# A change to a kernel

A Trainium2 kernel in raw Bass. Each change is traced through the code before it is run; then its result is given, and at the end why.

## The inputs

From the reference program:

~~~python
kernel_name = 'mk_seq_postln_d1_jaxref_r4_10acc4'
_drawn_inputs = setup_inputs
def setup_inputs(seed: int=0):
    np.random.seed(seed)
    _w = jnp.asarray
    def _L0_attn_setup():
        import jax, jax.numpy as jnp
        import numpy as np
        D_MODEL = 256
        D_STATE = 16
        D_CONV = 4
        EXPAND = 2
        D_INNER = EXPAND * D_MODEL
        DT_RANK = D_MODEL // 16
        BATCH = 4
        SEQ = 512
        key = jax.random.key(seed)
        ks = jax.random.split(key, 9)
        s = lambda k, shape, sc: jax.random.normal(k, shape, jnp.float32) * sc
        x = s(ks[0], (BATCH, SEQ, D_MODEL), 1.0)
        W_in = s(ks[1], (2 * D_INNER, D_MODEL), D_MODEL ** (-0.5))
        conv_w = s(ks[2], (D_INNER, D_CONV), D_CONV ** (-0.5))
        conv_b = s(ks[3], (D_INNER,), 0.02)
        W_xproj = s(ks[4], (DT_RANK + 2 * D_STATE, D_INNER), D_INNER ** (-0.5))
        W_dt = s(ks[5], (D_INNER, DT_RANK), DT_RANK ** (-0.5))
        b_dt = jax.random.uniform(ks[6], (D_INNER,), jnp.float32, -4.0, -1.0)
        A_log = jnp.log(jnp.tile(jnp.arange(1, D_STATE + 1, dtype=jnp.float32), (D_INNER, 1)))
        D_skip = jnp.ones((D_INNER,), jnp.float32)
        W_out = s(ks[7], (D_MODEL, D_INNER), D_INNER ** (-0.5))
        return dict(x=x, W_in=W_in, conv_w=conv_w, conv_b=conv_b, W_xproj=W_xproj, W_dt=W_dt, b_dt=b_dt, A_log=A_log, D_skip=D_skip, W_out=W_out)
    _L0_attn_in = _L0_attn_setup()
    def _L0_ffn_setup():
        import jax, jax.numpy as jnp
        import numpy as np
        DIM = 256
        HIDDEN = 768
        SCALE = 1.0 / 127.0
        def _dequant(w_int, dtype):
            return w_int.astype(dtype) * jnp.asarray(SCALE, dtype)
        key = jax.random.key(seed)
        k_x, k_g, k_u, k_d = jax.random.split(key, 4)
        x = jax.random.normal(k_x, (4, 512, DIM), dtype=jnp.float32)
        w_gate = jax.random.randint(k_g, (HIDDEN, DIM), -127, 128, dtype=jnp.int32)
        w_up = jax.random.randint(k_u, (HIDDEN, DIM), -127, 128, dtype=jnp.int32)
        w_down = jax.random.randint(k_d, (DIM, HIDDEN), -127, 128, dtype=jnp.int32)
        return {'x': x, 'w_gate': w_gate, 'w_up': w_up, 'w_down': w_down}
    _L0_ffn_in = _L0_ffn_setup()
    _d = {'L0_attn_x': _L0_attn_in['x'], 'L0_attn_W_in': _L0_attn_in['W_in'], 'L0_attn_conv_w': _L0_attn_in['conv_w'], 'L0_attn_conv_b': _L0_attn_in['conv_b'], 'L0_attn_W_xproj': _L0_attn_in['W_xproj'], 'L0_attn_W_dt': _L0_attn_in['W_dt'], 'L0_attn_b_dt': _L0_attn_in['b_dt'], 'L0_attn_A_log': _L0_attn_in['A_log'], 'L0_attn_D_skip': _L0_attn_in['D_skip'], 'L0_attn_W_out': _L0_attn_in['W_out'], 'L0_ffn_w_gate': _L0_ffn_in['w_gate'], 'L0_ffn_w_up': _L0_ffn_in['w_up'], 'L0_ffn_w_down': _L0_ffn_in['w_down']}
    _x0 = _d['L0_attn_x']
    _d['L0_attn_x'] = jax.random.normal(jax.random.fold_in(jax.random.key(seed), 1), (8, 1024, 256), dtype=_x0.dtype)
    del _x0
    return _d
def setup_inputs(seed=0):
    import zlib
    import numpy as np
    out = dict(_drawn_inputs(seed))
    spreads = {'L0_attn_D_skip': (1.0, 0.2)}
    factors = {'L0_attn_conv_b': 4.852}
    for name, (base, spread) in spreads.items():
        noise = np.random.default_rng([zlib.crc32(name.encode()), seed]).standard_normal(out[name].shape)
        drawn = base * np.exp(spread * noise) if base else spread * noise
        out[name] = jnp.asarray(drawn.astype(out[name].dtype))
    for name, factor in factors.items():
        out[name] = (out[name] * factor).astype(out[name].dtype)
    return out
~~~

## The kernel

This version passes the check below. Parts that the changes do not touch are left out, as marked.

~~~python
from contextlib import ExitStack
import concourse.bass as bass
from concourse import mybir
P = 128
T = 512
TB = T // P
TS = 32
DM = 256
DI = 512
CB = DI // P
N = 16
R = 16
KW = 4
HD = 768
HB = HD // P
DH = DM // P
EPS = 1e-5
QUADS = CB * N // 4
STEPS = CB * N
EXP_LN_SET = "natural_log_exp_and_others"
ALU = mybir.AluOpType
ACT = mybir.ActivationFunctionType
F32 = mybir.dt.float32
I32 = mybir.dt.int32
PE_SIDE = {
    (0, 0): ("xi", 0), (0, 1): ("gT", 0), (0, 2): ("xi", 1), (0, 3): ("gT", 1),
    (1, 0): ("xi", 2), (1, 1): ("gT", 2), (1, 2): ("xi", 3), (1, 3): ("gT", 3),
    (2, 0): ("z", 0), (2, 1): ("out", 0), (2, 2): ("z", 1), (2, 3): ("out", 1),
    (3, 0): ("z", 2), (3, 1): ("out", 2), (3, 2): ("z", 3), (3, 3): ("out", 3),
    (5, 1): ("x1T", 0), (5, 2): ("xproj", 0), (5, 3): ("x1T", 1),
    (6, 1): ("dt", 0), (6, 2): ("gate", 0), (6, 3): ("up", 0),
    (7, 1): ("dt", 1), (7, 2): ("gate", 1), (7, 3): ("up", 1),
    (8, 1): ("dt", 2), (8, 2): ("gate", 2), (8, 3): ("up", 2),
    (9, 1): ("dt", 3), (9, 2): ("gate", 3), (9, 3): ("up", 3),
    (10, 1): ("gate", 4), (10, 2): ("up", 4), (11, 1): ("gate", 5), (11, 2): ("up", 5),
    (12, 1): ("down", 0), (12, 3): ("down", 1), (13, 1): ("down", 2), (13, 3): ("down", 3),
}
ACT_SIDE = {
    (0, 1): ("xi", 0), (0, 2): ("gT", 0), (0, 3): ("xi", 1),
    (1, 0): ("gT", 1), (1, 1): ("xi", 2), (1, 2): ("gT", 2), (1, 3): ("xi", 3),
    (2, 0): ("gT", 3), (2, 1): ("z", 0), (2, 3): ("z", 1), (3, 1): ("z", 2), (3, 3): ("z", 3),
    (4, 0): ("silu", 0),
    (5, 2): ("x1T", 0), (5, 3): ("xproj", 0), (6, 0): ("x1T", 1),
    (6, 3): ("tanh", 0), (7, 3): ("tanh", 1), (8, 3): ("tanh", 2), (9, 3): ("tanh", 3),
    (10, 2): ("tanh", 4), (11, 2): ("tanh", 5),
    (12, 0): ("log", 0), (13, 2): ("log", 1),
}
DVE_SIDE = {
    (0, 0): [("dt_half", 1)], (0, 2): [("conv", 0, 0)], (0, 3): [("conv", 0, 1)],
    (1, 0): [("conv", 1, 0)], (1, 1): [("conv", 1, 1), ("gate_y", 3)],
    (1, 2): [("conv", 2, 0)], (1, 3): [("conv", 2, 1)],
    (2, 0): [("conv", 3, 0)], (2, 1): [("conv", 3, 1)], (2, 2): [("r1", 0)],
    (3, 0): [("r1", 1)], (3, 2): [("r1", 2)], (4, 0): [("r1", 3)], (4, 3): [("norm1", 0)],
    (5, 1): [("gate_y", 0)], (6, 2): [("xb", 0)], (7, 0): [("gs", 0)], (7, 1): [("hid", 0)],
    (7, 2): [("xb", 1)], (8, 0): [("gs", 1)], (8, 1): [("hid", 1)],
    (8, 2): [("xb", 2)], (9, 0): [("gs", 2)], (9, 1): [("gate_y", 1), ("hid", 2)],
    (9, 2): [("xb", 3)], (9, 3): [("min", 0)], (10, 0): [("gs", 3)], (10, 1): [("hid", 3)],
    (10, 3): [("gs", 4)], (11, 0): [("hid", 4)], (11, 3): [("gs", 5)], (12, 0): [("hid", 5)],
    (12, 2): [("dt_half", 0), ("min", 1)],
    (12, 3): [("r2", 0)], (13, 1): [("gate_y", 2), ("r2", 1)], (13, 3): [("r2", 2)],
    (14, 1): [("r2", 3)], (15, 0): [("norm2", 0)],
}
class Chunk:
    def __init__(self, row, half):
        self.row, self.half = row, half
    def __add__(self, d):
        return Chunk(self.row, self.half + d)
    @property
    def parity(self):
        return self.half % 2
    def count(self, per, i):
        return self.row * (2 * per) + (self.half * per + i)
    def tokens(self):
        return self.row * (2 * T) + self.half * T
def wait(eng, sem, value):
    if not isinstance(value, int) or value > 0:
        eng.wait_ge(sem, value)
def decay_bank(parity, i):
    return (i + parity) % 3
def decay_before(parity, i):
    if i >= 3:
        return i - 3
    bank = decay_bank(parity, i)
    return max(j for j in range(STEPS) if decay_bank(1 - parity, j) == bank) - STEPS
def mamba_ffn(nc, x, xT, W_inT, conv_w, conv_b, W_xT, W_dtT, b_dt, A_log, D_skip, W_outT,
              w_gT, w_uT, w_dT, out):
    ROWS = x.shape[0] // (2 * T)
    bc_dram = nc.dram_tensor("bc_scratch", [2 * N, T], F32, kind="Internal").ap()
    with ExitStack() as ctx:
        def sb(name, shape, dt=F32):
            return ctx.enter_context(nc.sbuf_tensor(name, shape, dt))
        def pb(name):
            return ctx.enter_context(nc.psum_tensor(name, [P, 512], F32))
        def sem(name):
            return ctx.enter_context(nc.semaphore(name))
# ... lines 96 to 115 left out
        xi = sb("xi", [P, 2, KW - 1 + T])
# ... lines 117 to 131 left out
        hid = sb("hid", [P, HB, T])
# ... lines 133 to 151 left out
        v_xb = sem("v_xb"); v_mn = sem("v_mn"); v_dt = sem("v_dt"); v_dtu = sem("v_dtu")
# ... lines 153 to 171 left out
        ALL_LOADED = 16 * len(loads)
        SETUP_V = 8
        block = ctx.enter_context(nc.Block())
        @block.sync
        def _(eng):
            def load_xt(k):
                eng.dma_start(xt[:, k.parity, :, :],
                              xT[:, bass.ds(k.tokens(), T)].rearrange("(a p) t -> p a t", p=P))\
                   .then_inc(l_xt[k.parity], 16)
            def spread_bc(k):
                wait(eng, a_dbl, k.count(1, 1))
                eng.dma_start(bc_dram, dbl[R:R + 2 * N, :]).then_inc(st_bc, 16)
                wait(eng, st_bc, k.count(16, 16))
                for n in range(N):
                    g, s = n // 4, n % 4
                    eng.dma_start(c_col[s:P - 3 + s:4, g, :], bc_dram[N + n, :].rearrange("(b t) -> t b", t=TS),
                                  allow_slow_non_contiguous=True).then_inc(l_c, 16)
            def load_b(g):
                src = bc_dram[4 * g:4 * g + 4, :].rearrange("(o n) t -> o n t", o=1)
                eng.dma_start(b_all[:, 4 * g:4 * g + 4, :], src.to_broadcast([P, 4, T]))\
                   .then_inc(l_b[g], 16)
            def store(k):
                wait(eng, v_o, k.count(4, 4))
                eng.dma_start(out[bass.ds(k.tokens(), T), :].rearrange("(a p) d -> p a d", p=P),
                              res[:, :, :]).then_inc(st_out, 16)
            def load_res(k):
                wait(eng, st_out, k.count(16, 0))
                eng.dma_start(res[:, :, :],
                              x[bass.ds(k.tokens(), T), :].rearrange("(a p) d -> p a d", p=P))\
                   .then_inc(l_res, 16)
            def chunk(k, tail, head, more):
                if tail:
                    load_res(k + -1)
                if head:
                    spread_bc(k + 1)
                if more:
                    if tail:
                        wait(eng, p_up, k.count(6, 0))
                    else:
                        wait(eng, p_z, k.count(4, 4))
                    load_xt(k + 2)
                if head:
                    for g in range(4):
                        wait(eng, g_dr, k.count(32, 24 + 2 * g + 2))
                        load_b(g)
                if tail:
                    store(k + -1)
            for dst, src in loads:
                eng.dma_start(dst, src).then_inc(l_w, 16)
            load_xt(Chunk(0, 0))
            load_xt(Chunk(0, 1))
            spread_bc(Chunk(0, 0))
            for g in range(4):
                load_b(g)
            for half in range(2):
                chunk(Chunk(0, half), half == 1, True, True)
            with eng.Fori(1, ROWS - 1) as row:
                for half in range(2):
                    chunk(Chunk(row, half), True, True, True)
            for half in range(2):
                chunk(Chunk(ROWS - 1, half), True, half == 0, False)
            kl = Chunk(ROWS - 1, 1)
            load_res(kl)
            store(kl)
            eng.wait_ge(st_out, 2 * ROWS * 16)
        @block.gpsimd
        def _(eng):
            def drive_unit(k, j):
                cb, n = j // 8, 2 * (j % 8)
                wait(eng, v_h, k.count(STEPS, 2 * (j - 4) + 2))
                if cb == 0 and n % 4 == 0:
                    wait(eng, l_b[n // 4], k.count(16, 16))
                if j % 16 == 0:
                    wait(eng, v_dtu, k.count(2, j // 16 + 1))
                src = dtu[:, cb, :].rearrange("p (o t) -> p o t", o=1).to_broadcast([P, 2, T])
                nc.gpsimd.tensor_tensor(drive[:, j % 4, :, :], src, b_all[:, n:n + 2, :],
                                        ALU.mult).then_inc(g_dr, 1)
            def diagonals(k, g):
                if g == 0:
                    wait(eng, l_c, k.count(16 * N, 16 * N))
                wait(eng, p_y, k.count(64, -64 + 4 * (12 + g) + 4))
                mask = of_token[:, :].rearrange("p (o t) -> p o t", o=1).to_broadcast([P, N, TS])
                col = c_col[:, g, :].rearrange("p (b o) -> p b o", o=1).to_broadcast([P, N, TS])
                nc.gpsimd.tensor_tensor(diag_c[:, g, :, :], mask, col, ALU.mult).then_inc(g_dc, 1)
            def inverse_std(k, norm):
                wait(eng, (v_s1, v_s2)[norm], k.count(8, 8))
                nc.gpsimd.tensor_tensor(var[:, norm, :], mv[:, norm, :, 1], eps[:, :], ALU.add)\
                  .then_inc(g_n[norm], 1)
                eng.wait_ge(g_n[norm], k.count(2, 1))
                nc.gpsimd.tensor_tensor(rstd[:, norm, :], var[:, norm, :], half_neg[:, :], ALU.pow)\
                  .then_inc(g_n[norm], 1)
            def chunk(k, tail, head):
                for q in range(QUADS):
                    drive_unit(k, 2 * q)
                    drive_unit(k, 2 * q + 1)
                    if q in (0, 1):
                        diagonals(k, q + 2)
                    if q == 4 and tail:
                        inverse_std(k + -1, 0)
                    if q == 14 and tail:
                        inverse_std(k + -1, 1)
                    if q in (14, 15) and head:
                        diagonals(k + 1, q - 14)
            nc.gpsimd.memset(ident[:, :], 0.0).then_inc(g_set, 1)
            nc.gpsimd.memset(half_neg[:, :], -0.5).then_inc(g_set, 1)
            nc.gpsimd.memset(eps[:, :], EPS).then_inc(g_set, 1)
            nc.gpsimd.memset(of_token[:, :], 1.0).then_inc(g_set, 1)
# ... lines 279 to 282 left out
            for base, sign in ((0, 1), (3, -1)):
                nc.gpsimd.affine_select(out=of_token[:, :], in_=of_token[:, :], compare_op=ALU.is_ge,
                                        fill=0.0, base=base, pattern=[[-4 * sign, TS]],
                                        channel_multiplier=sign).then_inc(g_set, 1)
                eng.wait_ge(g_set, 6 if sign > 0 else 7)
            diagonals(Chunk(0, 0), 0)
            diagonals(Chunk(0, 0), 1)
            for half in range(2):
                chunk(Chunk(0, half), half == 1, True)
            with eng.Fori(1, ROWS - 1) as row:
                for half in range(2):
                    chunk(Chunk(row, half), True, True)
            for half in range(2):
                chunk(Chunk(ROWS - 1, half), True, half == 0)
            inverse_std(Chunk(ROWS - 1, 1), 0)
            inverse_std(Chunk(ROWS - 1, 1), 1)
        @block.scalar
        def _(eng):
            act = nc.scalar.activation
            def decay_step(k, i):
                cb, n = i // N, i % N
                wait(eng, v_h, k.count(STEPS, decay_before(k.parity, i) + 1))
                if i % 32 == 0:
                    wait(eng, v_dt, k.count(2, i // 32 + 1))
                act(decay[decay_bank(k.parity, i)][:, :], dt[:, cb, :], ACT.Exp,
                    scale=a_neg[:, cb, n:n + 1]).then_inc(a_da, 1)
            def evacuate(k, g):
                wait(eng, p_t, k.count(64, g + 1))
                wait(eng, p_y, k.count(64, g - 3))
                act(hT[:, g % 4, :], tp[g % 2][:, :], ACT.Copy).then_inc(a_ev, 1)
            def copy_xi(k, cb):
                wait(eng, p_xi, k.count(4, cb + 1))
                if cb >= 2:
                    wait(eng, v_conv, k.count(24, 6 * (cb - 1)))
                else:
                    wait(eng, v_dt, k.count(2, 0))
                act(xi[:, cb % 2, KW - 1:], bx[:, :], ACT.Copy).then_inc(a_xi, 1)
            def copy_z(k, tb):
                wait(eng, p_z, k.count(4, tb + 1))
                wait(eng, v_yg, k.count(4, 0))
                act(sz[:, tb, :], bx[:, :], ACT.Copy).then_inc(a_z, 1)
            def silu_u(k):
                wait(eng, v_conv, k.count(24, 24))
                wait(eng, p_y, k.count(64, -64))
                act(u[:, k.parity, :, :], acc[:, :, :], ACT.Silu).then_inc(a_u, 1)
            def silu_z(k):
                eng.wait_ge(a_z, k.count(4, 4))
                act(sz[:, :, :], sz[:, :, :], ACT.Silu).then_inc(a_sz, 1)
            def copy_dbl(k):
                wait(eng, p_x, k.count(1, 1))
                wait(eng, st_bc, k.count(16, 0))
                act(dbl[:, :], bx[0:R + 2 * N, :], ACT.Copy).then_inc(a_dbl, 1)
            def softplus_log(k, half):
                tmp = xi[:, :, 0:T]
                wait(eng, v_mn, k.count(2, half + 1))
                act(tmp, tmp, ACT.Exp).then_inc(a_e, 1)
                eng.wait_ge(a_e, k.count(2, half + 1))
                act(tmp, tmp, ACT.Ln, bias=1.0).then_inc(a_ln, 1)
            def copy_gT(k, cb):
                wait(eng, p_gT, k.count(4, cb + 1))
                act(hid[:, cb, :], by[:, :], ACT.Copy).then_inc(a_gT, 1)
            def copy_x1T(k, dh):
                wait(eng, p_x1T, k.count(2, dh + 1))
                act(xt[:, (k.parity + 1) % 2, dh, :], by[:, :], ACT.Copy).then_inc(a_x1T, 1)
            def tanh_gate(k, m):
                wait(eng, p_gate, k.count(6, m + 1))
                act(hid[:, m, :], bx[:, :], ACT.Tanh, scale=0.5).then_inc(a_th, 1)
            def side(k, q, j, tail, head):
                what, i = ACT_SIDE.get((q, j), (None, 0))
                if what == "xi" and head:
                    copy_xi(k + 1, i)
                if what == "z":
                    copy_z(k, i)
                if what == "silu":
                    if head:
                        silu_u(k + 1)
                    silu_z(k)
                if what == "xproj" and head:
                    copy_dbl(k + 1)
                if what == "log" and head:
                    if i == 0:
                        nc.scalar.preload_act_table_set(EXP_LN_SET)
                    softplus_log(k + 1, i)
                if what == "gT" and tail:
                    copy_gT(k + -1, i)
                if what == "x1T" and tail:
                    copy_x1T(k + -1, i)
                if what == "tanh" and tail:
                    tanh_gate(k + -1, i)
            def chunk(k, tail, head, first=False):
                for q in range(QUADS):
                    for j in range(4):
                        i = 4 * q + 2 + j
                        if i < STEPS:
                            decay_step(k, i)
                        elif head:
                            decay_step(k + 1, i - STEPS)
                        if q >= 1:
                            evacuate(k, 4 * (q - 1) + j)
                        elif not first:
                            evacuate(k + -1, 60 + j)
                        side(k, q, j, tail, head)
# ... lines 385 to 414 left out
        def _(eng):
            tt, ts, stt = nc.vector.tensor_tensor, nc.vector.tensor_scalar, nc.vector.scalar_tensor_tensor
            def scan(k, i):
                q = i // 4
                wait(eng, a_da, k.count(STEPS, i + 1))
                if i % 2 == 0:
                    wait(eng, g_dr, k.count(32, i // 2 + 1))
                if i % 4 == 0:
                    wait(eng, p_t, k.count(64, 4 * (q - 1)))
                start = 0.0
                if k.parity:
                    start = state[:, i:i + 1]
                    if i == 0:
                        eng.wait_ge(v_st, k.count(QUADS // 2, QUADS // 2))
                elif i % 4 == 0 and q >= 2:
                    eng.wait_ge(v_st, k.count(QUADS // 2, q - 1))
                nc.vector.tensor_tensor_scan(h[:, q % 2, :, i % 4], decay[decay_bank(k.parity, i)][:, :],
                                             drive[:, (i // 2) % 4, i % 2, :], start, ALU.mult, ALU.add)\
                  .then_inc(v_h, 1)
            def save_state(k, q):
                eng.wait_ge(v_h, k.count(STEPS, 4 * q + 4))
                nc.vector.tensor_copy(state[:, 4 * q:4 * q + 4], h[:, q % 2, T - 1, :]).then_inc(v_st, 1)
            def gate_y(k, cb):
                wait(eng, p_y, k.count(64, 16 * (cb + 1)))
                if cb == 0:
                    wait(eng, a_sz, k.count(1, 1))
                    wait(eng, p_gT, k.count(4, 0))
                cols = slice(cb * P, (cb + 1) * P)
                tt(yg[:, :, cols], yb[:, :].rearrange("p (a c) -> p a c", c=P), sz[:, :, cols], ALU.mult)\
                    .then_inc(v_yg, 1)
            def conv(k, cb, part):
                s = cb % 2
                done = 6 * cb
                if part == 0:
                    wait(eng, v_conv, k.count(24, done))
                    wait(eng, v_dtu, k.count(2, 0))
                    if k.parity:
                        nc.vector.tensor_copy(xi[:, s, 0:KW - 1], hist[:, cb, :]).then_inc(v_conv, 1)
                    else:
                        nc.vector.memset(xi[:, s, 0:KW - 1], 0.0).then_inc(v_conv, 1)
                    wait(eng, a_xi, k.count(4, cb + 1))
                    wait(eng, a_u, k.count(1, 0))
# ... lines 457 to 468 left out
            def add_bias(k, cb):
                wait(eng, p_dt, k.count(4, cb + 1))
                if cb == 0:
                    wait(eng, a_u, k.count(1, 1))
                ts(acc[:, cb, :], bx[:, :], bdt[:, cb:cb + 1], None, ALU.add).then_inc(v_xb, 1)
            def clamp(k, half):
                eng.wait_ge(v_xb, k.count(4, 2 * half + 2))
                if half == 1:
                    eng.wait_ge(v_dt, k.count(2, 1))
                else:
                    eng.wait_ge(v_conv, k.count(24, 24))
                ts(xi[:, :, 0:T], acc[:, 2 * half:2 * half + 2, :], 40.0, None, ALU.min).then_inc(v_mn, 1)
            def dt_half(k, half):
                two = slice(2 * half, 2 * half + 2)
                wait(eng, a_ln, k.count(2, half + 1))
                wait(eng, a_da, k.count(STEPS, -STEPS + 32 * (half + 1)))
                tt(dt[:, two, :], acc[:, two, :], xi[:, :, 0:T], ALU.max).then_inc(v_dt, 1)
                eng.wait_ge(v_dt, k.count(2, half + 1))
                wait(eng, a_u, k.count(1, 1))
                wait(eng, g_dr, k.count(32, -32 + 16 * (half + 1)))
                tt(dtu[:, two, :], dt[:, two, :], u[:, k.parity, two, :], ALU.mult).then_inc(v_dtu, 1)
            def add_and_stats(k, tb, norm, ready, bank, done, stat):
                wait(eng, ready, k.count(4, tb + 1))
                if norm == 0 and tb == 0:
                    wait(eng, l_res, k.count(16, 16))
                tt(res[:, tb, :], bank[:, 0:DM], res[:, tb, :], ALU.add).then_inc(done, 1)
                eng.wait_ge(done, k.count(4, tb + 1))
                nc.vector.bn_stats(stats[:, norm, tb, :], res[:, tb, :]).then_inc(stat, 1)
                eng.wait_ge(stat, k.count(8, 2 * tb + 1))
                nc.vector.memset(spare[:, :], 0.0)
                nc.vector.bn_aggr(mv[:, norm, tb, :], stats[:, norm, tb, :]).then_inc(stat, 1)
            def normalise(k, norm, done):
                wait(eng, g_n[norm], k.count(2, 2))
                for tb in range(TB):
                    ts(res[:, tb, :], res[:, tb, :], mv[:, norm, tb, 0:1], rstd[:, norm, tb:tb + 1],
                       ALU.subtract, ALU.mult).then_inc(done, 1)
            def gate_silu(k, m):
                wait(eng, a_th, k.count(6, m + 1))
                stt(hid[:, m, :], hid[:, m, :], 1.0, bx[:, :], ALU.add, ALU.mult).then_inc(v_gs, 1)
            def hidden(k, m):
                wait(eng, p_up, k.count(6, m + 1))
                eng.wait_ge(v_gs, k.count(6, m + 1))
                tt(hid[:, m, :], by[:, :], hid[:, m, :], ALU.mult).then_inc(v_hid, 1)
            def side(k, q, j, tail, head, first):
                for what, i, *part in DVE_SIDE.get((q, j), []):
                    if what == "dt_half":
                        if i == 1:
                            dt_half(k, 1)
                        elif head:
                            dt_half(k + 1, 0)
                    if what == "conv" and head:
                        conv(k + 1, i, part[0])
                    if what == "gate_y":
                        if i < 3:
                            gate_y(k, i)
                        elif not first:
                            gate_y(k + -1, 3)
                    if what == "xb" and head:
                        add_bias(k + 1, i)
                    if what == "min" and head:
                        clamp(k + 1, i)
                    if what == "r1" and tail:
                        add_and_stats(k + -1, i, 0, p_out, by, v_r1, v_s1)
                    if what == "norm1" and tail:
                        normalise(k + -1, 0, v_x1)
                    if what == "gs" and tail:
                        gate_silu(k + -1, i)
                    if what == "hid" and tail:
                        hidden(k + -1, i)
                    if what == "r2" and tail:
                        add_and_stats(k + -1, i, 1, p_down, (by, bx)[i % 2], v_r2, v_s2)
                    if what == "norm2" and tail:
                        normalise(k + -1, 1, v_o)
            def chunk(k, tail, head, first=False):
                for q in range(QUADS):
                    for j in range(4):
                        scan(k, 4 * q + j)
                        side(k, q, j, tail, head, first)
                    if not k.parity:
                        save_state(k, q)
            eng.wait_ge(l_w, ALL_LOADED)
            for w, s in ((w_g, 1.0 / 127.0), (w_u, 1.0 / 127.0)):
                ts(w[:, :, :], w[:, :, :].bitcast(I32), s, None, ALU.mult).then_inc(v_set, 1)
            ts(w_d[:, :, :], w_d[:, :, :].bitcast(I32), 1.0 / 127.0, 0.5, ALU.mult, ALU.mult)\
                .then_inc(v_set, 1)
            eng.wait_ge(g_set, 5)
            for cb in range(CB):
                ts(diag_d[:, cb, :], ident[:, :], dsk[:, cb:cb + 1], None, ALU.mult).then_inc(v_set, 1)
            eng.wait_ge(a_set, 1)
            ts(a_neg[:, :, :], a_neg[:, :, :], -1.0, None, ALU.mult).then_inc(v_set, 1)
            k0 = Chunk(0, 0)
            for cb in range(CB):
                conv(k0, cb, 0)
                conv(k0, cb, 1)
            for cb in range(CB):
                add_bias(k0, cb)
            clamp(k0, 0)
            dt_half(k0, 0)
            clamp(k0, 1)
            for half in range(2):
                chunk(Chunk(0, half), half == 1, True, half == 0)
            with eng.Fori(1, ROWS - 1) as row:
                for half in range(2):
                    chunk(Chunk(row, half), True, True)
            for half in range(2):
                chunk(Chunk(ROWS - 1, half), True, half == 0)
            kl = Chunk(ROWS - 1, 1)
            gate_y(kl, 3)
            for tb in range(TB):
                add_and_stats(kl, tb, 0, p_out, by, v_r1, v_s1)
            normalise(kl, 0, v_x1)
            for m in range(HB):
                gate_silu(kl, m)
                hidden(kl, m)
# ... lines 583 to 586 left out
        def _(eng):
# ... lines 588 to 598 left out
            def skip_term(k, cb):
                wait(eng, v_yg, k.count(4, cb))
                wait(eng, a_u, k.count(1, 1))
                for tb in range(TB):
                    mm(yb[:, tb * P:(tb + 1) * P], u[:, k.parity, cb, tb * P:(tb + 1) * P],
                       diag_d[:, cb, :], start=tb == 0, stop=False, skip_group_check=True)
# ... lines 605 to 616 left out
            def product(bank, pairs, done):
                for i, (lhsT, rhs) in enumerate(pairs):
                    last = mm(bank, lhsT, rhs, start=i == 0, stop=i == len(pairs) - 1)
                last.then_inc(done, 1)
            def in_xi(k, cb, tail_before):
                if cb == 0:
                    wait(eng, l_xt[k.parity], k.row * 16 + (k.half // 2 + 1) * 16)
                    if tail_before:
                        wait(eng, v_r2, k.count(4, -8))
                    else:
                        wait(eng, v_xb, k.count(4, 0))
                else:
                    wait(eng, a_xi, k.count(4, cb))
                product(bx[:, :], [(w_in[:, d, cb * P:(cb + 1) * P], xt[:, k.parity, d, :])
                                   for d in range(DH)], p_xi)
            def in_z(k, tb, head):
                if tb == 0 and head:
                    wait(eng, a_xi, k.count(4, 8))
                if tb == 0 and not head:
                    wait(eng, v_r2, k.count(4, -4))
                if tb > 0:
                    wait(eng, a_z, k.count(4, tb))
                product(bx[:, :], [(xt[:, k.parity, d, tb * P:(tb + 1) * P], w_in[:, d, DI:2 * DI])
                                   for d in range(DH)], p_z)
            def x_proj(k, z_before):
                wait(eng, a_z, z_before)
                wait(eng, a_xi, k.count(4, 4))
                wait(eng, a_u, k.count(1, 1))
                product(bx[0:R + 2 * N, :], [(w_x[:, c, :], u[:, k.parity, c, :]) for c in range(CB)], p_x)
            def dt_proj(k, cb, tail):
                if cb == 0:
                    wait(eng, a_dbl, k.count(1, 1))
                else:
                    wait(eng, v_xb, k.count(4, cb))
                    if tail:
                        wait(eng, v_gs, (k + -2).count(6, cb))
                product(bx[:, :], [(w_dt[:, cb * P:(cb + 1) * P], dbl[0:R, :])], p_dt)
            def turn_gated(k, cb):
                wait(eng, v_yg, k.count(4, cb + 1))
                if cb == 0:
                    wait(eng, v_r2, k.count(4, -1))
                else:
                    wait(eng, a_gT, k.count(4, cb))
                for tb in range(TB):
                    last = nc.tensor.transpose(by[:, tb * P:(tb + 1) * P],
                                               yg[:, tb, cb * P:(cb + 1) * P], ident[:, :])
                last.then_inc(p_gT, 1)
            def out_proj(k, tb):
                if tb == 0:
                    wait(eng, a_gT, k.count(4, 4))
                else:
                    wait(eng, v_r1, k.count(4, tb))
                product(by[:, 0:DM], [(hid[:, c, tb * P:(tb + 1) * P], w_out[:, c, :])
                                      for c in range(CB)], p_out)
            def turn_x1(k, dh):
                if dh == 0:
                    wait(eng, v_x1, k.count(4, 4))
                else:
                    wait(eng, a_x1T, k.count(2, 1))
                for tb in range(TB):
                    last = nc.tensor.transpose(by[:, tb * P:(tb + 1) * P],
                                               res[:, tb, dh * P:(dh + 1) * P], ident[:, :])
                last.then_inc(p_x1T, 1)
            def gate_up(k, m, weight, bank, done):
                x1 = xt[:, (k.parity + 1) % 2, :, :]
                product(bank[:, :], [(weight[:, d, m * P:(m + 1) * P], x1[:, d, :])
                                     for d in range(DH)], done)
            def gate(k, m, dt_between, before):
                if m == 0:
                    wait(eng, a_x1T, k.count(2, 2))
                if dt_between and m < CB:
                    wait(eng, v_xb, (k + 2).count(4, m + 1))
                elif m > 0:
                    wait(eng, v_gs, k.count(6, m))
                else:
                    wait(eng, *before)
                gate_up(k, m, w_g, bx, p_gate)
            def up(k, m):
                if m == 0:
                    wait(eng, a_x1T, k.count(2, 2))
                else:
                    wait(eng, v_hid, k.count(6, m))
                gate_up(k, m, w_u, by, p_up)
            def down(k, tb):
                if tb < 2:
                    wait(eng, v_hid, k.count(6, 6))
                else:
                    wait(eng, v_r2, k.count(4, tb - 1))
                product((by, bx)[tb % 2][:, 0:DM], [(hid[:, m, tb * P:(tb + 1) * P], w_d[:, m, :])
                                                    for m in range(HB)], p_down)
            def side(k, q, j, tail, head, tail_before):
                what, i = PE_SIDE.get((q, j), (None, 0))
                if what == "xi" and head:
                    in_xi(k + 1, i, tail_before)
                if what == "z":
                    in_z(k, i, head)
                if what == "xproj" and head:
                    x_proj(k + 1, k.count(4, 4))
                if what == "dt" and head:
                    dt_proj(k + 1, i, tail)
                if what == "gT" and tail:
                    turn_gated(k + -1, i)
                if what == "out" and tail:
                    out_proj(k + -1, i)
                if what == "x1T" and tail:
                    turn_x1(k + -1, i)
                if what == "gate" and tail:
                    gate(k + -1, i, head, (a_z, k.count(4, 4)))
                if what == "up" and tail:
                    up(k + -1, i)
                if what == "down" and tail:
                    down(k + -1, i)
            def chunk(k, tail, head, first=False, second=False):
                for q in range(QUADS):
                    for j in range(4):
                        g = 4 * (q - 1) + j
                        if g >= 0:
                            transposes(k, g)
                        elif not first:
                            transposes(k + -1, 64 + g)
                        side(k, q, j, tail, head, not (first or second))
                        if g >= 1:
                            sum_states(k, g - 1)
                        elif not first:
                            sum_states(k + -1, 63 + g)
            eng.wait_ge(l_w, ALL_LOADED)
            eng.wait_ge(g_set, 5)
            eng.wait_ge(v_set, SETUP_V)
            k0 = Chunk(0, 0)
            for cb in range(CB):
                in_xi(k0, cb, False)
            x_proj(k0, 0)
            for cb in range(CB):
                dt_proj(k0, cb, False)
            for half in range(2):
                chunk(Chunk(0, half), half == 1, True, half == 0, half == 1)
            with eng.Fori(1, ROWS - 1) as row:
                for half in range(2):
                    chunk(Chunk(row, half), True, True)
            for half in range(2):
# ... lines 757 to 763 left out
                turn_gated(kl, cb)
            for tb in range(TB):
                out_proj(kl, tb)
            for dh in range(DH):
                turn_x1(kl, dh)
            for m in range(HB):
                gate(kl, m, False, (v_r2, kl.count(4, 0)))
                up(kl, m)
            for tb in range(TB):
                down(kl, tb)
def kernel(L0_attn_x, L0_attn_W_in, L0_attn_conv_w, L0_attn_conv_b, L0_attn_W_xproj, L0_attn_W_dt,
           L0_attn_b_dt, L0_attn_A_log, L0_attn_D_skip, L0_attn_W_out, L0_ffn_w_gate, L0_ffn_w_up,
           L0_ffn_w_down):
# ... lines 777 to 779 left out
    def columns(v):
        return np.asarray(v).reshape(-1, P).T
# ... lines 782 to 790 left out
    args = [nc.dram_tensor(k, v.shape, mybir.dt.from_np(v.dtype), kind="ExternalInput").ap()
            for k, v in arrays.items()]
    out = nc.dram_tensor("out", x.shape, F32, kind="ExternalOutput").ap()
# ... lines 794 to 797 left out
~~~

## The check

Each version is built for the chip and then run in the instruction-level simulator with its race detector on. The run must end, and the outputs must be finite and agree with the reference within bounds. A version can fail by a data race, a semaphore race, a deadlock, NaN or inf, wrong values, a read of memory that it has not written, or a refusal by the build. The simulator fills memory that was never written with NaN and refuses most reads of bytes that still belong to an earlier tile. The race detector takes semaphore waits and drains, with what follows from them, as order. Queue order serves between TensorE's matmuls and transposes, except in the row-tile case below; on another engine it does not order a compute instruction's write after an earlier compute instruction's read, whatever the distance. It also counts as data races, when nothing orders them, two engines on one PSUM bank and 32-partition quadrant, reads included; two matmuls from different row tiles of one tiling mode into one bank and quadrant; and two Pool instructions in which different Q7 cores both read or both write the same 16 partitions, the cores being counted from each operand's start partition. A wait on an engine's compute instruction covers its earlier compute instructions. Most reads of SBUF or PSUM bytes last written under another tensor's name are refused, padding included.

## Change 1, to the kernel above

~~~diff
--- before.py
+++ after.py
@@ -23,42 +23,42 @@
 F32 = mybir.dt.float32
 I32 = mybir.dt.int32
 PE_SIDE = {
-    (0, 0): ("xi", 0), (0, 1): ("gT", 0), (0, 2): ("xi", 1), (0, 3): ("gT", 1),
-    (1, 0): ("xi", 2), (1, 1): ("gT", 2), (1, 2): ("xi", 3), (1, 3): ("gT", 3),
-    (2, 0): ("z", 0), (2, 1): ("out", 0), (2, 2): ("z", 1), (2, 3): ("out", 1),
-    (3, 0): ("z", 2), (3, 1): ("out", 2), (3, 2): ("z", 3), (3, 3): ("out", 3),
-    (5, 1): ("x1T", 0), (5, 2): ("xproj", 0), (5, 3): ("x1T", 1),
-    (6, 1): ("dt", 0), (6, 2): ("gate", 0), (6, 3): ("up", 0),
-    (7, 1): ("dt", 1), (7, 2): ("gate", 1), (7, 3): ("up", 1),
-    (8, 1): ("dt", 2), (8, 2): ("gate", 2), (8, 3): ("up", 2),
-    (9, 1): ("dt", 3), (9, 2): ("gate", 3), (9, 3): ("up", 3),
-    (10, 1): ("gate", 4), (10, 2): ("up", 4), (11, 1): ("gate", 5), (11, 2): ("up", 5),
-    (12, 1): ("down", 0), (12, 3): ("down", 1), (13, 1): ("down", 2), (13, 3): ("down", 3),
+    (0, 0): [("xi", 0)], (0, 1): [("gT", 0)], (0, 2): [("xi", 1)], (0, 3): [("gT", 1)],
+    (1, 0): [("xi", 2)], (1, 1): [("gT", 2)], (1, 2): [("xi", 3)], (1, 3): [("gT", 3)],
+    (2, 0): [("z", 0)], (2, 1): [("out", 0)], (2, 3): [("z", 1)],
+    (3, 0): [("out", 1)], (3, 1): [("z", 2)], (3, 3): [("z", 3)],
+    (4, 0): [("out", 2)], (4, 2): [("out", 3)], (5, 1): [("xproj", 0)],
+    (5, 3): [("x1T", 0)], (6, 0): [("dt", 0)], (6, 1): [("dt", 1), ("x1T", 1)],
+    (6, 2): [("dt", 2)], (6, 3): [("dt", 3)],
+    (7, 1): [("gate", 0)], (7, 3): [("up", 0)], (8, 1): [("gate", 1)], (8, 3): [("up", 1)],
+    (9, 1): [("gate", 2)], (9, 3): [("up", 2)], (10, 1): [("gate", 3)], (10, 3): [("up", 3)],
+    (11, 1): [("gate", 4)], (11, 3): [("up", 4)], (12, 1): [("gate", 5)], (12, 3): [("up", 5)],
+    (13, 2): [("down", 0)], (14, 0): [("down", 1)], (14, 2): [("down", 2)], (15, 1): [("down", 3)],
 }
 ACT_SIDE = {
-    (0, 1): ("xi", 0), (0, 2): ("gT", 0), (0, 3): ("xi", 1),
-    (1, 0): ("gT", 1), (1, 1): ("xi", 2), (1, 2): ("gT", 2), (1, 3): ("xi", 3),
-    (2, 0): ("gT", 3), (2, 1): ("z", 0), (2, 3): ("z", 1), (3, 1): ("z", 2), (3, 3): ("z", 3),
-    (4, 0): ("silu", 0),
-    (5, 2): ("x1T", 0), (5, 3): ("xproj", 0), (6, 0): ("x1T", 1),
-    (6, 3): ("tanh", 0), (7, 3): ("tanh", 1), (8, 3): ("tanh", 2), (9, 3): ("tanh", 3),
-    (10, 2): ("tanh", 4), (11, 2): ("tanh", 5),
-    (12, 0): ("log", 0), (13, 2): ("log", 1),
+    (0, 1): [("xi", 0)], (0, 2): [("gT", 0)], (0, 3): [("xi", 1)],
+    (1, 0): [("gT", 1)], (1, 1): [("xi", 2)], (1, 2): [("gT", 2)], (1, 3): [("xi", 3)],
+    (2, 0): [("gT", 3)], (2, 1): [("z", 0)], (3, 0): [("z", 1)], (3, 2): [("z", 2)],
+    (4, 0): [("z", 3), ("silu", 0)],
+    (5, 2): [("xproj", 0)], (6, 0): [("x1T", 0)], (6, 2): [("x1T", 1)],
+    (7, 2): [("tanh", 0)], (8, 2): [("tanh", 1)], (9, 2): [("tanh", 2)], (10, 2): [("tanh", 3)],
+    (11, 2): [("tanh", 4)], (12, 2): [("tanh", 5)],
+    (13, 0): [("log", 0)], (14, 2): [("log", 1)],
 }
 DVE_SIDE = {
     (0, 0): [("dt_half", 1)], (0, 2): [("conv", 0, 0)], (0, 3): [("conv", 0, 1)],
     (1, 0): [("conv", 1, 0)], (1, 1): [("conv", 1, 1), ("gate_y", 3)],
     (1, 2): [("conv", 2, 0)], (1, 3): [("conv", 2, 1)],
-    (2, 0): [("conv", 3, 0)], (2, 1): [("conv", 3, 1)], (2, 2): [("r1", 0)],
-    (3, 0): [("r1", 1)], (3, 2): [("r1", 2)], (4, 0): [("r1", 3)], (4, 3): [("norm1", 0)],
-    (5, 1): [("gate_y", 0)], (6, 2): [("xb", 0)], (7, 0): [("gs", 0)], (7, 1): [("hid", 0)],
-    (7, 2): [("xb", 1)], (8, 0): [("gs", 1)], (8, 1): [("hid", 1)],
-    (8, 2): [("xb", 2)], (9, 0): [("gs", 2)], (9, 1): [("gate_y", 1), ("hid", 2)],
-    (9, 2): [("xb", 3)], (9, 3): [("min", 0)], (10, 0): [("gs", 3)], (10, 1): [("hid", 3)],
-    (10, 3): [("gs", 4)], (11, 0): [("hid", 4)], (11, 3): [("gs", 5)], (12, 0): [("hid", 5)],
-    (12, 2): [("dt_half", 0), ("min", 1)],
-    (12, 3): [("r2", 0)], (13, 1): [("gate_y", 2), ("r2", 1)], (13, 3): [("r2", 2)],
-    (14, 1): [("r2", 3)], (15, 0): [("norm2", 0)],
+    (2, 0): [("conv", 3, 0)], (2, 1): [("conv", 3, 1)], (2, 3): [("r1", 0)],
+    (3, 1): [("r1", 1)], (4, 1): [("r1", 2)], (4, 3): [("r1", 3)], (5, 0): [("norm1", 0)],
+    (5, 1): [("gate_y", 0)], (6, 1): [("xb", 0)], (6, 2): [("xb", 1)],
+    (6, 3): [("xb", 2)], (7, 0): [("xb", 3)], (7, 1): [("min", 0)],
+    (7, 3): [("gs", 0)], (8, 1): [("hid", 0)], (8, 3): [("gs", 1)], (9, 1): [("gate_y", 1), ("hid", 1)],
+    (9, 3): [("gs", 2)], (10, 1): [("hid", 2)], (10, 3): [("gs", 3)], (11, 1): [("hid", 3)],
+    (11, 3): [("gs", 4)], (12, 1): [("hid", 4)], (12, 3): [("gs", 5)], (13, 1): [("hid", 5), ("gate_y", 2)],
+    (13, 3): [("dt_half", 0), ("min", 1)],
+    (14, 0): [("r2", 0)], (14, 2): [("r2", 1)], (15, 0): [("r2", 2)], (15, 2): [("r2", 3)],
+    (15, 3): [("norm2", 0)],
 }
 class Chunk:
     def __init__(self, row, half):
@@ -348,27 +348,27 @@
                 wait(eng, p_gate, k.count(6, m + 1))
                 act(hid[:, m, :], bx[:, :], ACT.Tanh, scale=0.5).then_inc(a_th, 1)
             def side(k, q, j, tail, head):
-                what, i = ACT_SIDE.get((q, j), (None, 0))
-                if what == "xi" and head:
-                    copy_xi(k + 1, i)
-                if what == "z":
-                    copy_z(k, i)
-                if what == "silu":
-                    if head:
-                        silu_u(k + 1)
-                    silu_z(k)
-                if what == "xproj" and head:
-                    copy_dbl(k + 1)
-                if what == "log" and head:
-                    if i == 0:
-                        nc.scalar.preload_act_table_set(EXP_LN_SET)
-                    softplus_log(k + 1, i)
-                if what == "gT" and tail:
-                    copy_gT(k + -1, i)
-                if what == "x1T" and tail:
-                    copy_x1T(k + -1, i)
-                if what == "tanh" and tail:
-                    tanh_gate(k + -1, i)
+                for what, i in ACT_SIDE.get((q, j), []):
+                    if what == "xi" and head:
+                        copy_xi(k + 1, i)
+                    if what == "z":
+                        copy_z(k, i)
+                    if what == "silu":
+                        if head:
+                            silu_u(k + 1)
+                        silu_z(k)
+                    if what == "xproj" and head:
+                        copy_dbl(k + 1)
+                    if what == "log" and head:
+                        if i == 0:
+                            nc.scalar.preload_act_table_set(EXP_LN_SET)
+                        softplus_log(k + 1, i)
+                    if what == "gT" and tail:
+                        copy_gT(k + -1, i)
+                    if what == "x1T" and tail:
+                        copy_x1T(k + -1, i)
+                    if what == "tanh" and tail:
+                        tanh_gate(k + -1, i)
             def chunk(k, tail, head, first=False):
                 for q in range(QUADS):
                     for j in range(4):
@@ -643,13 +643,11 @@
                 wait(eng, a_xi, k.count(4, 4))
                 wait(eng, a_u, k.count(1, 1))
                 product(bx[0:R + 2 * N, :], [(w_x[:, c, :], u[:, k.parity, c, :]) for c in range(CB)], p_x)
-            def dt_proj(k, cb, tail):
+            def dt_proj(k, cb):
                 if cb == 0:
                     wait(eng, a_dbl, k.count(1, 1))
                 else:
                     wait(eng, v_xb, k.count(4, cb))
-                    if tail:
-                        wait(eng, v_gs, (k + -2).count(6, cb))
                 product(bx[:, :], [(w_dt[:, cb * P:(cb + 1) * P], dbl[0:R, :])], p_dt)
             def turn_gated(k, cb):
                 wait(eng, v_yg, k.count(4, cb + 1))
@@ -681,15 +679,12 @@
                 x1 = xt[:, (k.parity + 1) % 2, :, :]
                 product(bank[:, :], [(weight[:, d, m * P:(m + 1) * P], x1[:, d, :])
                                      for d in range(DH)], done)
-            def gate(k, m, dt_between, before):
+            def gate(k, m, before):
                 if m == 0:
                     wait(eng, a_x1T, k.count(2, 2))
-                if dt_between and m < CB:
-                    wait(eng, v_xb, (k + 2).count(4, m + 1))
-                elif m > 0:
+                    wait(eng, *before)
+                else:
                     wait(eng, v_gs, k.count(6, m))
-                else:
-                    wait(eng, *before)
                 gate_up(k, m, w_g, bx, p_gate)
             def up(k, m):
                 if m == 0:
@@ -705,27 +700,27 @@
                 product((by, bx)[tb % 2][:, 0:DM], [(hid[:, m, tb * P:(tb + 1) * P], w_d[:, m, :])
                                                     for m in range(HB)], p_down)
             def side(k, q, j, tail, head, tail_before):
-                what, i = PE_SIDE.get((q, j), (None, 0))
-                if what == "xi" and head:
-                    in_xi(k + 1, i, tail_before)
-                if what == "z":
-                    in_z(k, i, head)
-                if what == "xproj" and head:
-                    x_proj(k + 1, k.count(4, 4))
-                if what == "dt" and head:
-                    dt_proj(k + 1, i, tail)
-                if what == "gT" and tail:
-                    turn_gated(k + -1, i)
-                if what == "out" and tail:
-                    out_proj(k + -1, i)
-                if what == "x1T" and tail:
-                    turn_x1(k + -1, i)
-                if what == "gate" and tail:
-                    gate(k + -1, i, head, (a_z, k.count(4, 4)))
-                if what == "up" and tail:
-                    up(k + -1, i)
-                if what == "down" and tail:
-                    down(k + -1, i)
+                for what, i in PE_SIDE.get((q, j), []):
+                    if what == "xi" and head:
+                        in_xi(k + 1, i, tail_before)
+                    if what == "z":
+                        in_z(k, i, head)
+                    if what == "xproj" and head:
+                        x_proj(k + 1, k.count(4, 4))
+                    if what == "dt" and head:
+                        dt_proj(k + 1, i)
+                    if what == "gT" and tail:
+                        turn_gated(k + -1, i)
+                    if what == "out" and tail:
+                        out_proj(k + -1, i)
+                    if what == "x1T" and tail:
+                        turn_x1(k + -1, i)
+                    if what == "gate" and tail:
+                        gate(k + -1, i, (v_xb, (k + 1).count(4, 4)) if head else (a_z, k.count(4, 4)))
+                    if what == "up" and tail:
+                        up(k + -1, i)
+                    if what == "down" and tail:
+                        down(k + -1, i)
             def chunk(k, tail, head, first=False, second=False):
                 for q in range(QUADS):
                     for j in range(4):
@@ -747,7 +742,7 @@
                 in_xi(k0, cb, False)
             x_proj(k0, 0)
             for cb in range(CB):
-                dt_proj(k0, cb, False)
+                dt_proj(k0, cb)
             for half in range(2):
                 chunk(Chunk(0, half), half == 1, True, half == 0, half == 1)
             with eng.Fori(1, ROWS - 1) as row:
@@ -767,7 +762,7 @@
             for dh in range(DH):
                 turn_x1(kl, dh)
             for m in range(HB):
-                gate(kl, m, False, (v_r2, kl.count(4, 0)))
+                gate(kl, m, (v_r2, kl.count(4, 0)))
                 up(kl, m)
             for tb in range(TB):
                 down(kl, tb)
~~~

### Trace

**Step 1. The diff, hunk by hunk.**
- Tables: PE_SIDE and ACT_SIDE become lists. Many sites move: "z"/"out", "xproj", all four "dt" into q=6, gates and ups to (7,1)..(12,3), "down" to (13,2)..(15,1), "log" to (13,0)/(14,2). In DVE_SIDE, "r1" ends at (4,3), norm1 moves to (5,0), "xb" to (6,1)..(7,0), "min" 0 to (7,1), "gs"/"hid" to (7,3)..(13,1), and "r2" to (14,0), (14,2), (15,0), (15,2), norm2 to (15,3). Touches bx, by, hid, res, acc, xi.
- Scalar `side`: loops over a list.
- `dt_proj`: loses `tail` and its v_gs wait (bx).
- `gate`: m=0 takes `before`, later m wait on v_gs (bx).
- Tensor `side`: loops over a list; gate's `before` is v_xb 4 or a_z.
- Setup and final calls: arguments dropped to match.

The GpSimd block has no hunk.

**Step 2. Arities.** `dt_proj(k0, cb)`, `gate(kl, m, (v_r2, ...))` and the side calls match the new signatures. `ACT_SIDE.get((q, j), [])` yields pairs, and so does PE_SIDE. No mismatch.

**Step 3. bx order with the dt wait removed.** Could dt_proj overwrite a live gate result? In chunk k the bx users are, in PE order: xi 0..3, z 0..3, xproj, dt 0..3, gate 0..5, down 1, down 3. xi 0 waits `v_r2, k.count(4, -8)`. With its argument k+1, this covers r2 of chunk k-2, hence that chunk's earlier gs as well. z 0 waits a_xi; xproj waits `a_z, z_before`; dt 0 waits a_dbl; dt cb waits v_xb cb. Gate 0 waits `(k + 1).count(4, 4)` on v_xb, so all dt results have been read. Gate m waits v_gs m. Down 1 waits v_hid 6, which follows gs 5 on Vector. The removed wait concerned the old interleaving of dt with gates; the bank stays ordered.

**Step 4. z and silu.** PE z 3 is at (3,3) and waits a_z 3, from ACT (3,2). ACT (4,0) copies z 3, then runs silu_u and silu_z, the latter after `eng.wait_ge(a_z, k.count(4, 4))`. xproj at PE (5,1) waits a_u, from (4,0). No cycle.

**Step 5. by and the first norm, against GpSimd's program order.** GpSimd at q=4 issues units 8 and 9, then `inverse_std(k + -1, 0)`, which waits v_s1 8. r1 3 is now at DVE (4,3), after scan 19. Does scan 19 need a unit behind that wait? Scan 18 waits g_dr 18//2+1 = 10, which is unit 9, already issued. r1 3 needs p_out 4 from PE (4,2). That slot first does transposes 14, of quad 3 (scans 12..15; the body is partly left out). out 3 waits v_r1 3 from DVE (4,1). All of it is reachable. norm1 at (5,0) comes after scan 20, which needs unit 10, issued after inverse_std; inverse_std does not need norm1. This one closes, with exactly one unit to spare.

**Step 6. x1T, xproj, dt.** PE x1T 0 at (5,3) waits v_x1 4 from DVE (5,0). ACT copies it at (6,0), then PE x1T 1 at (6,1) waits a_x1T 1. dt 1 at (6,1) waits v_xb 1, from DVE (6,1) after scan 25. DVE (7,0) xb 3 waits p_dt 4 from PE (6,3); scan 28 before it waits p_t 24, given by transposes 23 at PE (6,3). Vector runs ahead of PE by a quad, so this resolves.

**Step 7. xi and dt.** Clamp 0 at (7,1) waits v_conv 24 and v_xb 2, so xi is free of the convolution. ACT log 0 at (13,0) waits v_mn 1; dt_half 0 at DVE (13,3) waits a_ln 1. decay_step(k+1, 0) at ACT (15,2) needs v_dt 1. Ordered.

**Step 8. The second norm, by the same method as step 5.** The lines in GpSimd's chunk are unchanged:
`drive_unit(k, 2 * q)`, `drive_unit(k, 2 * q + 1)`, then `if q == 14 and tail: inverse_std(k + -1, 1)`.
So the order is unit 28, unit 29, inverse_std 1, diagonals(k+1, 0) when head holds, unit 30, unit 31.
inverse_std 1 begins with `wait(eng, (v_s1, v_s2)[norm], k.count(8, 8))`: for chunk k-1 it needs all eight v_s2 increments. `add_and_stats` gives two per block (bn_stats and bn_aggr, both `.then_inc(stat, 1)`), so r2 0..3 must all finish.

Does any r2 stand behind unit 30? Vector's chunk does `scan(k, 4 * q + j)` then `side(...)`. At (15,0) the scan is i=60, even, with `wait(eng, g_dr, k.count(32, i // 2 + 1))`: it needs 31 units of this chunk. The 31st is unit 30. r2 2 is the side of (15,0), after scan 60, and r2 3 is at (15,2), after scan 62.
When Vector reaches scan 60, only r2 0 (14,0) and r2 1 (14,2) are done: v_s2 has 4 of this chunk's 8. GpSimd has made 30 g_dr increments.

So GpSimd waits for v_s2 8, held by Vector, and Vector waits for g_dr 31, held by GpSimd. No other instruction increments either semaphore among the printed lines: v_s2 comes only from add_and_stats with norm 1, g_dr only from drive_unit.

The old table had r2 3 at (14,1), after scan 57, whose even partner 56 needs g_dr 29 = unit 28, ahead of inverse_std. The move crosses that limit.

**Step 9. First occurrence.** Chunk(0,0) has tail False, so inverse_std is skipped and it runs through. Chunk(0,1) has tail True with k-1 = Chunk(0,0): v_s2 target 8, reached 4. g_dr target for scan 60 is 32+31 = 63, reached 62. It stops in the second chunk, before the Fori loop.

**Step 10. Anything earlier?** hid: tanh writes hid[m] after p_gate, later on PE than out 3; hid m follows gs m; down waits v_hid 6. res: norm1 waits g_n, r2 follows x1T through p_down. In SP, load_xt(k+2) waits p_up for all of k-1, now at (12,3), before the load_b waits; up needs nothing from those. No race turned up in the printed lines. Parts of conv, transposes and sum_states are left out, but they cannot supply g_dr or v_s2 to either waiter in the way required.

**Step 11. Forecast.** The cycle of step 8 depends on program order on two in-order queues, so it holds on every schedule. The other moves close. The run should stop in Chunk(0,1) with GpSimd on v_s2 and Vector on g_dr, the remaining engines waiting behind them: a deadlock.

Verdict before the run: it deadlocks (chance of passing: 2 in 100).

### Result

The version deadlocked.

~~~text
DeadlockException: Deadlock detected!
simulate(): machine quiescent with 43 timeline(s) still parked — deadlock:
  core 0 I-147: parked on SemWait { wait: SyncWait { sync_type: semaphore, id: 154, ant_name: Some("g_dr"), wait_mode: sem_ge_imm, wait_value: Some(64), wait_reg: None }, receive_overhead_ns: 0 }
  core 0 I-1759: parked on SemWait { wait: SyncWait { sync_type: semaphore, id: 136, ant_name: Some("v_h"), wait_mode: sem_ge_imm, wait_value: Some(125), wait_reg: None }, receive_overhead_ns: 8 }
  core 0 I-4432: parked on SemWait { wait: SyncWait { sync_type: semaphore, id: 154, ant_name: Some("g_dr"), wait_mode: sem_ge_imm, wait_value: Some(63), wait_reg: None }, receive_overhead_ns: 11 }
  core 0 I-489: parked on SemWait { wait: SyncWait { sync_type: semaphore, id: 150, ant_name: Some("v_s2"), wait_mode: sem_ge_imm, wait_value: Some(8), wait_reg: None }, receive_overhead_ns: 35 }
  core 0 I-8180: parked on SemWait { wait: SyncWait { sync_type: semaphore, id: 124, ant_name: Some("a_ev"), wait_mode: sem_ge_imm, wait_value: Some(122), wait_reg: None }, receive_overhead_ns: 29 }
[cut]
~~~

## Trying a fix

Step 8 found this cycle. In Chunk(0,1), Vector's scan 60 is parked on `g_dr` 63, GpSimd's `inverse_std` on `v_s2` 8; `g_dr` 64 is SP's `load_b(3)`, `v_h` 125 ACT's decay step 63. PE's `a_ev` 122 likely lies in left-out code; the message is cut.

~~~diff
--- before.py
+++ after.py
@@ -269,5 +269,5 @@
                     if q == 4 and tail:
                         inverse_std(k + -1, 0)
-                    if q == 14 and tail:
+                    if q == 15 and tail:
                         inverse_std(k + -1, 1)
                     if q in (14, 15) and head:
~~~

Units 30 and 31 now precede the second `inverse_std`, so scans 60 to 63 and the last two r2 blocks can finish; norm2 at (15, 3) then gets its `g_n`. The counts and the moved tables stay. `diagonals(k + 1, 1)` still waits behind r2 3, which needs nothing from it. The final row's head=False path and any race that the stop hid remain the risk, as the run never got past Chunk(0,1); this is moderate. Chance of passing: 90 in 100.

The patched version passed the check.

The run confirms that all chunks finish once `inverse_std(k + -1, 1)` follows units 30 and 31, and that the stop in Chunk(0,1) hid no second fault that this check finds; it was not run on a chip. The patch cures the fault and keeps the moved tables. In the order, `diagonals(k + 1, 1)` still queues behind r2 3. That norm2 at (15, 3) follows r2 3 with only scan 63 between them comes from the tables of change 1, not from the patch.

## Why change 1 failed

The rule comes from the code: two in-order instruction streams deadlock when each waits for an increment that the other has queued behind its own wait. Before the change r2 3 sat at (14, 1), after scan 57, which needs only units 0 to 28. All four r2 steps could therefore finish before unit 30 was issued. A chip would hang too (not run).

The trace in hindsight. Step 8 decided it, with step 9 placing it in Chunk(0,1). Step 5 is false in "with exactly one unit to spare": r1 3 follows scan 19, which needs 10 units, and units 0 to 9 are exactly the 10 issued before `inverse_std(k + -1, 0)`, so none is spare; its closing still holds. Steps 5 and 6 name transposes, whose body is left out: their place in the order is printed, but that transposes 14 belongs to quad 3 and that transposes 23 gives p_t 24 is inferred from the p_t waits of `evacuate` and `scan`. The first run left the race closings of steps 3, 7 and 10 untested for later chunks; the patched version ran through those chunks and the check found no race.

To carry over. When a change moves work later on one engine, find every other engine's wait for that work and check that nothing queued behind that wait is needed, directly or through a third engine, by anything now in front of the moved work.
